# A change to a kernel

A Trainium2 kernel in Tile. Each change is traced through the code before it is run; then its result is given, and at the end why.

## The inputs

From the reference program:

~~~python
kernel_name = 'mk_decoder_postln_d2_seqx_r4_32e19d'
~~~

The reference program's inputs, by name, type and shape:

~~~text
x: float32 [32, 100, 256]
ctx_1024: float32 [32, 361, 256]
fside_BxSxS2_0: float32 [32, 100, 361]
L0_attn_w_qkv: float32 [768, 256]
L0_attn_b_qkv: float32 [768]
L0_attn_w_o: float32 [256, 256]
L0_attn_b_o: float32 [256]
L0_xattn_Wq: float32 [256, 256]
L0_xattn_bq: float32 [256]
L0_xattn_Wk: float32 [256, 256]
L0_xattn_bk: float32 [256]
L0_xattn_Wv: float32 [256, 256]
L0_xattn_bv: float32 [256]
L0_xattn_Wo: float32 [256, 256]
L0_xattn_bo: float32 [256]
L0_xattn_distance_scaling: float32 []
L0_ffn_weight: float32 [256, 256]
L0_ffn_ln_gamma: float32 [256]
L0_ffn_ln_beta: float32 [256]
L1_attn_Wq: float32 [16, 16]
L1_attn_Wk: float32 [16, 16]
L1_attn_Wv: float32 [16, 16]
L1_attn_W_out: float32 [256, 256]
L1_attn_b_out: float32 [256]
L1_xattn_Wq: float32 [256, 256]
L1_xattn_bq: float32 [256]
L1_xattn_Wk: float32 [256, 256]
L1_xattn_bk: float32 [256]
L1_xattn_Wv: float32 [256, 256]
L1_xattn_bv: float32 [256]
L1_xattn_Wo: float32 [256, 256]
L1_xattn_bo: float32 [256]
L1_ffn_Wg: float32 [256, 8]
L1_ffn_bg: float32 [8]
L1_ffn_W1: float32 [8, 256, 256]
L1_ffn_b1: float32 [8, 256]
L1_ffn_W2: float32 [8, 256, 256]
L1_ffn_b2: float32 [8, 256]
~~~

## The kernel

This version passes the check below.

~~~python
from contextlib import ExitStack
import numpy as np
import concourse.bass as bass
import concourse.tile as tile
from concourse import bass_isa, mybir
from concourse.masks import make_identity
from concourse._compat import with_exitstack
F32 = mybir.dt.float32
I32 = mybir.dt.int32
AF = mybir.ActivationFunctionType
ALU = mybir.AluOpType
AX = mybir.AxisListType
B, S, D, H, DH = 32, 100, 256, 16, 16
SK = 361
E = 8
P = 128
NC2 = D // P
NG = 4
KCH = [(0, 120), (120, 120), (240, 122)]
SLOTS = 5
GROUP = 4
ROW = D + 2
WROW = 2 * NC2 * D + NC2
PER_EXPERT = B * S // P
BLOCKS = PER_EXPERT + E - 1
BLOCKS_AT_MOST = E * PER_EXPERT + E - 1
FILLS = 23
NO_TOKEN = 1.0e6
LAYER = (0, SLOTS * B + 20)
LOWEST = -3.4028235e38
QB = 128.0
FFN_EPS = 1e-05
def head(g, j):
    return 8 * (g // 2) + 2 * j + g % 2
class Step:
    def __init__(self, scores, turn, sums):
        self.scores, self.turn, self.sums = scores, turn, sums
@with_exitstack
def decoder_kernel(ctx: ExitStack, tc: tile.TileContext, a: dict, out: bass.AP):
    nc = tc.nc
    const = ctx.enter_context(tc.tile_pool(name="const", bufs=1))
    state = ctx.enter_context(tc.tile_pool(name="state", bufs=1))
    x_all = state.tile([S, B, ROW], F32, name="x_all")
    xs = [x_all[:, b, :D] for b in range(B)]
    xnT = state.tile([P, NC2, B, S], F32, name="xnT")
    absmax = state.tile([P, B], F32, name="absmax")
    regions = tc.dram_tile([BLOCKS_AT_MOST * P, ROW], F32, name="regions")
    table = state.tile([P, 2, BLOCKS], I32, name="table")
    mhalf = const.tile([P, 1], F32, name="mhalf")
    nc.gpsimd.memset(mhalf, -0.5)
    def layer_norm_scale(pool, src, eps, kind, tag):
        n = src.shape[0]
        st = pool.tile([n, 6], F32, tag="ln_st", name=f"st_{tag}")
        nc.vector.bn_stats(st, src)
        mv = pool.tile([n, 2], F32, tag=f"ln_mv_{kind}", name=f"mv_{tag}")
        nc.vector.bn_aggr(mv, st)
        rs = pool.tile([n, 1], F32, tag=f"ln_rs_{kind}", name=f"rs_{tag}")
        nc.gpsimd.tensor_scalar_add(rs, mv[:, 1:2], eps)
        nc.gpsimd.tensor_tensor(rs, rs, mhalf[:n], ALU.pow)
        return mv[:, 0:1], rs
    def centre_and_scale(dst, src, scale):
        nc.vector.tensor_scalar(dst, src, scale[0], scale[1], ALU.subtract, ALU.mult)
    with ExitStack() as att:
        w1 = att.enter_context(tc.tile_pool(name="w1", bufs=1))
        w2 = att.enter_context(tc.tile_pool(name="w2", bufs=2))
        sm = att.enter_context(tc.tile_pool(name="sm", bufs=4))
        ps_s = att.enter_context(tc.tile_pool(name="ps_s", bufs=1, space=bass.MemoryType.PSUM))
        ps_r = att.enter_context(tc.tile_pool(name="ps_r", bufs=4, space=bass.MemoryType.PSUM))
        att.enter_context(tc.manual_schedule())
        def bank(tag):
            return ps_r.tile([P, 512], F32, tag="r", name=f"r_{tag}")
        def split(t, n):
            return t.rearrange("p (n s) -> p n s", n=n)
        nc.scalar.preload_act_table_set("natural_log_exp_and_others")
        ident = const.tile([P, P], F32, name="ident")
        make_identity(nc, ident)
        tiny = const.tile([P, 1], F32, name="tiny")
        nc.gpsimd.memset(tiny, 1e-09)
        nc.gpsimd.memset(absmax, 0.0)
        ids = const.tile([S, B], I32, name="ids")
        nc.gpsimd.iota(ids, [[S, B]], base=0, channel_multiplier=1)
        nc.vector.tensor_copy(x_all[:, :, D + 1], ids)
        no_token = const.tile([P, ROW], F32, name="no_token")
        nc.gpsimd.memset(no_token, 0.0)
        nc.gpsimd.memset(no_token[:, D + 1:], NO_TOKEN)
        c = {}
        def load(*names, eng=None):
            for n in names:
                c[n] = const.tile(list(a[n].shape), F32, name=f"c_{n}")
                (eng or nc.sync).dma_start(c[n], a[n])
        def load_row(*names, eng=None):
            for n in names:
                w = a[n].shape[1]
                c[n] = const.tile([P, w], F32, name=f"c_{n}")
                (eng or nc.sync).dma_start(c[n], a[n].to_broadcast([P, w]))
        nc.sync.dma_start(xs[0], a["x"][0])
        load("l0s_wq", "l0s_wk")
        load("parity", "l0s_bq", "l0s_bk", "l0s_bv", "l0x_bq", "l0x_bk", "l0x_bv", "l1x_bq", "l1x_bk", "l1x_bv",
             eng=nc.scalar)
        load("l0s_wv")
        load("l0s_wo", "l0x_wk", eng=nc.scalar)
        for b in range(1, 4):
            nc.sync.dma_start(xs[b], a["x"][b])
        load_row("l0s_bo", "dscale", "l0x_bo")
        load("l0x_wv", "l0x_wq")
        load("l0x_wo", "ffn_w", eng=nc.scalar)
        load_row("ffn_g", "ffn_b")
        def load_late():
            load("l1s_wq", "l1s_wk", "l1s_wv", "l1s_wo", "l1x_wq", "l1x_wk", "l1x_wv", "l1x_wo", "wg")
            load_row("l1s_bo", "l1x_bo", "bg", "rank", "base", "order")
            load("below")
        ndist = const.tile([P, 1], F32, name="ndist")
        nc.vector.tensor_scalar(ndist, c["dscale"], -1.0, None, ALU.mult)
        nc.vector.tensor_tensor(ndist, ndist, c["dscale"], ALU.min)
        def masked(scale, bias, name):
            sc = const.tile([P, 2], F32, name=f"{name}_scale")
            nc.vector.tensor_scalar(sc, c["parity"], scale, None, ALU.mult)
            if bias is None:
                return sc, None
            bs = const.tile([P, 2, NC2], F32, name=f"{name}_bias")
            for p in range(2):
                nc.vector.tensor_scalar(bs[:, p, :], bias, sc[:, p:p + 1], None, ALU.mult)
            return sc, bs
        qm = {("s", 0): masked(1.0 / 16.0, c["l0s_bq"], "qm_s0"), ("x", 0): masked(0.25, c["l0x_bq"], "qm_x0"),
              ("s", 1): masked(1.0 / 16.0, None, "qm_s1"), ("x", 1): masked(0.25, c["l1x_bq"], "qm_x1")}
        def fold_value_bias(n):
            wide = w1.tile([P, NC2, P], F32, tag="fold", name=f"fold_{n}")
            nc.vector.tensor_copy(wide, c[n + "_bv"].unsqueeze(2).to_broadcast([P, NC2, P]))
            ps = bank(f"fold_{n}")[:, :D]
            for k in range(NC2):
                nc.tensor.matmul(ps, lhsT=wide[:, k, :], rhs=c[n + "_wo"][:, k, :], start=(k == 0), stop=(k == NC2 - 1))
            nc.vector.tensor_tensor(c[n + "_bo"], ps, c[n + "_bo"], ALU.add)
        def pair(shape, name):
            return [w1.tile(shape, F32, name=f"{name}_{i}") for i in range(2)]
        v_self = pair([P, H, 32], "v_self")
        v_cross = pair([P, len(KCH), H, 32], "v_cross")
        pr_cross = pair([S, NG, SK + 1], "pr")
        for t in v_self:
            nc.gpsimd.memset(t[:, :, DH:], 1.0)
        for t in v_cross:
            nc.gpsimd.memset(t[:, :, :, DH:], 1.0)
        for t in pr_cross:
            nc.gpsimd.memset(t[:, :, SK:], 0.0)
        zero = const.tile([S, SK], F32, name="zero")
        nc.gpsimd.memset(zero, 0.0)
        def next_tile(tiles):
            tiles.append(tiles.pop(0))
            return tiles[-1]
        live = {}
        def transpose_rows(src, kind, tag, dst=None):
            ps = bank(f"x_{kind}{tag}")[:, :NC2 * S]
            for k in range(NC2):
                nc.tensor.transpose(ps[:, k * S:(k + 1) * S], src[:, k * P:(k + 1) * P], ident[:S, :S])
            if dst is None:
                dst = w2.tile([P, NC2, S], F32, tag=f"xT_{kind}", name=f"xT_{kind}{tag}")
            nc.scalar.copy(dst, split(ps, NC2))
            return dst
        def project(ps, w, srcT):
            for m in range(NC2):
                if len(w.shape) == 2:
                    nc.tensor.matmul(ps[:, m, :], lhsT=w, rhs=srcT[:, m, :], start=True, stop=True)
                    continue
                for k in range(NC2):
                    nc.tensor.matmul(ps[:, m, :], lhsT=w[:, k, m * P:(m + 1) * P], rhs=srcT[:, k, :],
                                     start=(k == 0), stop=(k == NC2 - 1))
        def mask_queries(ps, kind, l, tag):
            scale, bias = qm[kind, l]
            qz = w2.tile([P, 2, NC2, S], F32, tag=f"qz_{kind}", name=f"qz_{kind}_{tag}")
            for p in range(2):
                if bias is None:
                    nc.scalar.activation(qz[:, p], ps, AF.Identity, scale=scale[:, p:p + 1])
                else:
                    nc.vector.scalar_tensor_tensor(qz[:, p], ps, scale[:, p:p + 1],
                                                   bias[:, p, :].unsqueeze(2).to_broadcast([P, NC2, S]),
                                                   ALU.mult, ALU.add)
            return qz
        def score(dst, qz, kT, g, j):
            k, p = divmod(g, 2)
            rows = slice(32 * j, 32 * j + 32)
            nc.tensor.matmul(dst, lhsT=qz[rows, p, k, :], rhs=kT[rows, k, :], start=True, stop=True)
        def score_banks(tag):
            return ps_s.tile([P, NG, 512], F32, tag="s", name=f"sc_{tag}")
        def normalised(avs, tag):
            psn = bank(f"n_{tag}")[:S].rearrange("p (h r) -> p h r", r=32)
            for g in range(NG):
                nc.tensor.transpose(psn[:, g * NG:(g + 1) * NG, :].rearrange("p h r -> p (h r)"), avs[:, g, :], ident)
            rc = sm.tile([S, H], F32, tag="rc", name=f"rc_{tag}")
            nc.vector.reciprocal(rc, psn[:, :, DH])
            o = w2.tile([S, H, DH], F32, tag="o", name=f"o_{tag}")
            nc.vector.tensor_tensor(o, psn[:, :, :DH], rc.unsqueeze(2).to_broadcast([S, H, DH]), ALU.mult)
            return o
        def add_share(share, kind, b, tag):
            y = w2.tile([S, D], F32, tag=f"y_{kind}", name=f"y_{kind}{tag}")
            nc.gpsimd.tensor_tensor(y, xs[b], share[:S], ALU.add)
            return y
        def residual(oT, w_o, y, weight, kind, tag):
            pso = bank(f"o_{kind}{tag}")[:S, :D]
            for k in range(NC2):
                nc.tensor.matmul(pso, lhsT=oT[:, k, :], rhs=w_o[:, k, :], start=(k == 0), stop=(k == NC2 - 1))
            nc.vector.scalar_tensor_tensor(y, y, weight, pso, ALU.mult, ALU.add)
            return layer_norm_scale(sm, y, 1e-05, kind, f"{kind}{tag}")
        def self_step(l, b):
            t, tag = live[l, b], f"s{l}_{b}"
            def scores():
                sc = score_banks(tag)
                sg = sc[:S, :, :NG * S].rearrange("p j (g k) -> p j g k", k=S)
                for g in range(NG):
                    for j in range(NG):
                        score(sg[:, j, g, :], t["qz_s"], t["kT_s"], g, j)
                pr = w1.tile([S, NG, NG, S], F32, tag="prs", name=f"pr_{tag}")
                mx = sm.tile([S, NG, NG], F32, tag="mx", name=f"mx_{tag}")
                nc.vector.tensor_reduce(mx, sg, AX.X, ALU.max)
                def centre():
                    nc.vector.tensor_tensor(pr, sg, mx.unsqueeze(3).to_broadcast([S, NG, NG, S]), ALU.subtract)
                t["pr_s"] = pr
                return [centre]
            def turn(i):
                if i == 0:
                    t["pT_s"] = w1.tile([S, NG, NG, S], F32, tag="pTs", name=f"pT_{tag}")
                for g in ((0, 1), (2,), (3,))[i]:
                    pt = split(bank(f"t_{tag}_{g}")[:S, :NG * S], NG)
                    for j in range(NG):
                        nc.tensor.transpose(pt[:, j, :], t["pr_s"][:, j, g, :], ident[:S, :S])
                    nc.scalar.activation(t["pT_s"][:, g], pt, AF.Exp)
            def sums():
                av = split(bank(f"a_{tag}")[:, :NG * S], NG)
                for g in range(NG):
                    for j in range(NG):
                        nc.tensor.matmul(av[32 * j:32 * j + 32, g, :], lhsT=t["v_s"][:S, head(g, j), :],
                                         rhs=t["pT_s"][:, g, j, :], start=True, stop=True)
                t["av_s"] = w2.tile([P, NG, S], F32, tag="avs_s", name=f"avs_{tag}")
                nc.scalar.copy(t["av_s"], av)
            return Step(scores, turn, sums)
        def cross_step(l, b, g):
            t, tag = live[l, b], f"x{l}_{b}_{g}"
            def scores():
                sc = score_banks(tag)[:S, :, :SK]
                for j in range(NG):
                    score(sc[:, j, :], t["qz_x"], t["kT_x"], g, j)
                pr = t["pr_x", g] = next_tile(pr_cross)
                bias = zero if l else t["bias"]
                def centre(j):
                    def do():
                        mx = sm.tile([S, 1], F32, tag="mxx", name=f"mx_{tag}_{j}")
                        nc.vector.tensor_tensor_reduce(pr[:, j, :SK], sc[:, j, :], bias, 1.0, LOWEST, ALU.add, ALU.max, mx)
                        nc.gpsimd.tensor_tensor(pr[:, j, :SK], pr[:, j, :SK], mx.to_broadcast([S, SK]), ALU.subtract)
                    return do
                return [centre(j) for j in range(NG)]
            def turn(i):
                k0, n = KCH[i]
                if i == 0:
                    t["pT_x", g] = w2.tile([P, len(KCH), NG, S], F32, tag="pT", name=f"pT_{tag}")
                pt = split(bank(f"t_{tag}_{i}")[:, :NG * S], NG)
                for j in range(NG):
                    nc.tensor.transpose(pt[:n, j, :], t["pr_x", g][:, j, k0:k0 + n], ident[:S, :S])
                nc.scalar.activation(t["pT_x", g][:n, i], pt[:n], AF.Exp)
            def sums():
                if g == 0:
                    t["av_x"] = w2.tile([P, NG, S], F32, tag="avs_x", name=f"avs_{tag}")
                av = bank(f"a_{tag}")[:, :S]
                for i, (k0, n) in enumerate(KCH):
                    n = min(n, SK - k0)
                    for j in range(NG):
                        nc.tensor.matmul(av[32 * j:32 * j + 32, :], lhsT=t["v_x"][:n, i, head(g, j), :],
                                         rhs=t["pT_x", g][:n, i, j, :], start=(i == 0), stop=(i == len(KCH) - 1))
                nc.scalar.copy(t["av_x"][:, g, :], av)
            return Step(scores, turn, sums)
        plan, steps = {}, {}
        def at(slot, place, do):
            plan.setdefault((slot, place), []).append(do)
        def plan_batch(l, b):
            start = LAYER[l] + SLOTS * b
            early = LAYER[l] + (2 * b - 8 if b < 4 else SLOTS * (b - 4) + 2)
            t = live[l, b] = {}
            pre, sx = ("l0s", "l0x") if l == 0 else ("l1s", "l1x")
            tag = f"{l}_{b}"
            def keep(key, f):
                def do():
                    t[key] = f()
                return do
            def load_ctx():
                ct = w2.tile([P, NC2, SK], F32, tag="ctx", name=f"ctx_{tag}")
                nc.sync.dma_start(ct, a["ctxT"][b])
                return ct
            def load_dist():
                d = w2.tile([S, SK], F32, tag="dist", name=f"dist_{tag}")
                nc.sync.dma_start(d, a["dist"][b])
                return d
            def distance_bias():
                nc.scalar.activation(t["bias"], t["bias"], AF.Ln, bias=tiny[:S])
                nc.scalar.activation(t["bias"], t["bias"], AF.Identity, scale=ndist[:S])
            def clipped():
                xq = w2.tile([P, NC2, S], F32, tag="xq", name=f"xq_{b}")
                nc.vector.tensor_scalar(xq, xnT[:, :, b, :], xscale, QB - FFN_EPS, ALU.mult, ALU.min)
                nc.vector.tensor_scalar(xq, xq, -QB + FFN_EPS, None, ALU.max)
                return xq
            def feed_forward():
                psf = bank(f"f_{b}")[:S, :D]
                for k in range(NC2):
                    nc.tensor.matmul(psf, lhsT=t["xq"][:, k, :], rhs=wq[:, k, :], start=(k == 0), stop=(k == NC2 - 1))
                y = t["y_f"] = w2.tile([S, D], F32, tag="y_f", name=f"y_f{b}")
                nc.vector.scalar_tensor_tensor(y, psf, yscale[:S], xs[b], ALU.mult, ALU.add)
                return layer_norm_scale(sm, y, 1e-05, "f", f"f_{b}")
            def self_queries():
                t["qk"] = split(bank(f"qk_{tag}")[:, :4 * S], 4)
                project(t["qk"][:, :2, :], c[pre + "_wq"], t["xT"])
                t["qz_s"] = mask_queries(t["qk"][:, :2, :], "s", l, tag)
            def self_keys():
                ps = t["qk"][:, 2:, :]
                project(ps, c[pre + "_wk"], t["xT"])
                kT = t["kT_s"] = w2.tile([P, NC2, S], F32, tag="kT_s", name=f"kT_s{tag}")
                if l:
                    nc.scalar.copy(kT, ps)
                else:
                    for m in range(NC2):
                        nc.scalar.activation(kT[:, m, :], ps[:, m, :], AF.Identity, bias=c["l0s_bk"][:, m:m + 1])
            def self_values():
                w = c[pre + "_wv"]
                ps = bank(f"v_{tag}")[:S, :D]
                for k in range(NC2):
                    if len(w.shape) == 2:
                        nc.tensor.matmul(ps[:, k * P:(k + 1) * P], lhsT=t["xT"][:, k, :], rhs=w, start=True, stop=True)
                    else:
                        nc.tensor.matmul(ps, lhsT=t["xT"][:, k, :], rhs=w[:, k, :], start=(k == 0), stop=(k == NC2 - 1))
                v = next_tile(v_self)
                nc.scalar.copy(v[:S, :, :DH], ps.rearrange("p (h d) -> p h d", d=DH))
                return v
            def cross_queries():
                ps = split(bank(f"q_{tag}")[:, :NC2 * S], NC2)
                project(ps, c[sx + "_wq"], t["x2T"])
                return mask_queries(ps, "x", l, tag)
            def cross_keys(m):
                if m == 0:
                    t["kT_x"] = w2.tile([P, NC2, SK], F32, tag="kT_x", name=f"kT_x{tag}")
                ps = bank(f"k_{tag}_{m}")[:, :SK]
                for k in range(NC2):
                    nc.tensor.matmul(ps, lhsT=c[sx + "_wk"][:, k, m * P:(m + 1) * P], rhs=t["ctx"][:, k, :],
                                     start=(k == 0), stop=(k == NC2 - 1))
                nc.scalar.activation(t["kT_x"][:, m, :], ps, AF.Identity, bias=c[sx + "_bk"][:, m:m + 1])
            def cross_values(i):
                k0, n = KCH[i]
                n = min(n, SK - k0)
                if i == 0:
                    t["v_x"] = next_tile(v_cross)
                if i != 1:
                    t["psv"] = bank(f"v_{tag}_{i}")
                ps = t["psv"][:n, (i % 2) * D:(i % 2 + 1) * D]
                for k in range(NC2):
                    nc.tensor.matmul(ps, lhsT=t["ctx"][:, k, k0:k0 + n], rhs=c[sx + "_wv"][:, k, :],
                                     start=(k == 0), stop=(k == NC2 - 1))
                if i == 1:
                    nc.scalar.copy(t["v_x"][:n, 0:2, :, :DH],
                                   t["psv"][:n].rearrange("p (i h d) -> p i h d", i=2, d=DH))
                elif i == 2:
                    nc.scalar.copy(t["v_x"][:n, 2, :, :DH], ps.rearrange("p (h d) -> p h d", d=DH))
            def feed_forward_input():
                xn = t["xn"] = w2.tile([S, D], F32, tag="xn", name=f"xn_{b}")
                mean, rs = t["ln_n"]
                nc.vector.scalar_tensor_tensor(xn, xs[b], mean, c["ffn_g"][:S], ALU.subtract, ALU.mult)
                nc.vector.scalar_tensor_tensor(xn, xn, rs, c["ffn_b"][:S], ALU.mult, ALU.add)
                nc.vector.tensor_reduce(absmax[:S, b:b + 1], xn, AX.X, ALU.max, apply_absolute_value=True)
            def router():
                first, n = group_of(b)
                if b == first:
                    routed["logits"] = w2.tile([S, GROUP, E], F32, tag="logits", name=f"logits_{b}")
                ps = bank(f"l_{b}")[:S, :E]
                for k in range(NC2):
                    nc.tensor.matmul(ps, lhsT=t["x3T"][:, k, :], rhs=c["wg"][:, k, :], start=(k == 0), stop=(k == NC2 - 1))
                nc.vector.tensor_tensor(routed["logits"][:, b - first, :], ps, c["bg"][:S], ALU.add)
            def flat(o):
                return o.rearrange("p h d -> p (h d)")
            kv = start - 5
            if l and b < 2:
                kv = LAYER[l] - 18 + 2 * b
            at(kv - 5 if kv == start - 5 else kv - 2, 0, keep("ctx", load_ctx))
            if l == 0:
                if b > 3:
                    at(early - 10, 0, lambda: nc.sync.dma_start(xs[b], a["x"][b]))
                at(start - 7, 0, keep("bias", load_dist))
                at(start - 4, 3, distance_bias)
            else:
                at(early - 7, 2, keep("xq", clipped))
                at(early - 6, 1, keep("ln_f", feed_forward))
                at(early - 5, 1, lambda: centre_and_scale(xs[b], t["y_f"], t["ln_f"]))
            at(early - 4, 0, keep("xT", lambda: transpose_rows(xs[b], "s", tag)))
            at(early - 3, 0, self_queries)
            at(early - 3, 1, self_keys)
            at(early - 2, 1, keep("v_s", self_values))
            steps[early] = self_step(l, b)
            at(early, 0, keep("y_s", lambda: add_share(c[pre + "_bo"], "s", b, tag)))
            at(early + 1, 0, keep("o_s", lambda: normalised(t["av_s"], f"s{tag}")))
            at(early + 1, 3, keep("oT_s", lambda: transpose_rows(flat(t["o_s"]), "os", tag)))
            at(early + 2, 2, keep("ln_s", lambda: residual(t["oT_s"], c[pre + "_wo"], t["y_s"], 1.0 if l else 2.0, "s", tag)))
            at(early + 3, 2, lambda: centre_and_scale(xs[b], t["y_s"], t["ln_s"]))
            at(start - 4, 0, keep("x2T", lambda: transpose_rows(xs[b], "x", tag)))
            at(start - 4, 2, keep("qz_x", cross_queries))
            at(kv, 2, lambda: cross_keys(0))
            at(kv + 1, 1, lambda: cross_keys(1))
            at(kv + 2, 2, lambda: cross_values(0))
            at(kv + 2, 3, lambda: cross_values(1))
            at(kv + 3, 1, lambda: cross_values(2))
            for g in range(NG):
                steps[start + (0, 1, 3, 4)[g]] = cross_step(l, b, g)
            at(start + 5, 0, keep("y_x", lambda: add_share(c[sx + "_bo"], "x", b, tag)))
            at(start + 5, 2, keep("o_x", lambda: normalised(t["av_x"], f"x{tag}")))
            at(start + 6, 0, keep("oT_x", lambda: transpose_rows(flat(t["o_x"]), "ox", tag)))
            at(start + 7, 1, keep("ln_x", lambda: residual(t["oT_x"], c[sx + "_wo"], t["y_x"], 1.0, "x", tag)))
            at(start + 8, 1, lambda: centre_and_scale(xs[b], t["y_x"], t["ln_x"]))
            if l == 0:
                at(start + 8, 2, keep("ln_n", lambda: layer_norm_scale(sm, xs[b], 0.001, "n", f"n_{b}")))
                at(start + 9, 3, feed_forward_input)
                at(start + 11, 3, lambda: transpose_rows(t["xn"], "n", tag, dst=xnT[:, :, b, :]))
            else:
                at(start + 9, 0, keep("x3T", lambda: transpose_rows(xs[b], "m", tag)))
                at(start + 10, 1, router)
                first, n = group_of(b)
                if b == first + n - 1:
                    at(start + 10, 3, lambda: probabilities(first, n))
                    at(start + 11, 3, lambda: places(first, n))
                    for i in range(n):
                        at(start + 12 + i, 1, lambda i=i: send(first + i))
        routed = {}
        ones = const.tile([S, P], F32, name="ones")
        nc.gpsimd.memset(ones, 1.0)
        sofar = const.tile([S, E], F32, name="sofar")
        nc.gpsimd.memset(sofar, 0.0)
        row = const.tile([S, B], F32, name="row")
        place = const.tile([S, B], I32, name="place")
        def group_of(b):
            if b == B - 1:
                return b, 1
            first = b // GROUP * GROUP
            return first, min(GROUP, B - 1 - first)
        def over_experts(t):
            return t.unsqueeze(2).to_broadcast([S, t.shape[1], E])
        def probabilities(first, n):
            lg = routed["logits"][:, :n, :]
            col = sm.tile([S, GROUP], F32, tag="col", name=f"col_{first}")[:, :n]
            nc.vector.tensor_reduce(col, lg, AX.X, ALU.max)
            nc.vector.tensor_tensor(lg, lg, over_experts(col), ALU.subtract)
            nc.scalar.activation(lg, lg, AF.Exp)
            nc.vector.tensor_reduce(col, lg, AX.X, ALU.add)
            nc.vector.reciprocal(col, col)
            nc.vector.tensor_tensor(lg, lg, over_experts(col), ALU.mult)
            top = x_all[:, first:first + n, D]
            nc.vector.tensor_reduce(top, lg, AX.X, ALU.max)
            hot = routed["hot"] = w2.tile([S, GROUP, E], F32, tag="hot", name=f"hot_{first}")[:, :n, :]
            nc.vector.tensor_tensor(hot, lg, over_experts(top), ALU.is_equal)
            nc.vector.tensor_tensor(hot, hot, c["rank"][:S].unsqueeze(1).to_broadcast([S, n, E]), ALU.mult)
            nc.vector.tensor_reduce(col, hot, AX.X, ALU.max)
            nc.vector.tensor_tensor(hot, hot, over_experts(col), ALU.is_equal)
        def places(first, n):
            hot = routed["hot"]
            ahead = w2.tile([S, GROUP, E], F32, tag="ahead", name=f"ahead_{first}")[:, :n, :]
            for i in range(n):
                nc.vector.tensor_copy(ahead[:, i, :], sofar)
                nc.vector.tensor_tensor(sofar, sofar, hot[:, i, :], ALU.add)
            ps = bank(f"p_{first}")[:S, :n * E]
            for k, (w, v) in enumerate(((c["below"], hot), (ones[:, :S], ahead))):
                nc.tensor.matmul(ps, lhsT=w, rhs=v.rearrange("p g e -> p (g e)"), start=(k == 0), stop=(k == 1))
            ps = ps.rearrange("p (g e) -> p g e", e=E)
            nc.vector.tensor_tensor(ahead, ps, c["base"][:S].unsqueeze(1).to_broadcast([S, n, E]), ALU.add)
            nc.vector.tensor_tensor(ahead, ahead, hot, ALU.mult)
            nc.vector.tensor_reduce(row[:, first:first + n], ahead, AX.X, ALU.add)
        def scatter(group, **kw):
            i = nc.gpsimd.indirect_dma_start(in_offset=None, **kw).ins
            tc.declare_no_dep(i, group=group, reason="every token has a row of its own")
            tc.add_to_no_dep_group(group, i)
        def send(b):
            nc.gpsimd.tensor_copy(place[:, b:b + 1], row[:, b:b + 1])
            scatter("regions", out=regions, out_offset=bass.IndirectOffsetOnAxis(ap=place[:, b:b + 1], axis=0),
                    in_=x_all[:, b, :])
        def fill(i):
            n = BLOCKS_AT_MOST // FILLS
            nc.sync.dma_start(regions[i * n * P:(i + 1) * n * P].rearrange("(p r) w -> p r w", p=P),
                              no_token.unsqueeze(1).to_broadcast([P, n, ROW]))
        def block_table():
            ps = bank("counts")[:, :E]
            nc.tensor.matmul(ps, lhsT=ones, rhs=sofar, start=True, stop=True)
            full = w1.tile([P, E, B], F32, tag="full", name="full")
            nc.vector.tensor_tensor(full[:, :, :PER_EXPERT], ps.unsqueeze(2).to_broadcast([P, E, PER_EXPERT]),
                                    c["order"][:, :PER_EXPERT].unsqueeze(1).to_broadcast([P, E, PER_EXPERT]), ALU.is_gt)
            n = sm.tile([P, E], F32, tag="tb_n", name="tb_n")
            nc.vector.tensor_reduce(n, full[:, :, :PER_EXPERT], AX.X, ALU.add)
            upto = sm.tile([P, E], F32, tag="tb_upto", name="tb_upto")
            nc.vector.tensor_copy(upto[:, 0:1], n[:, 0:1])
            for e in range(1, E):
                nc.vector.tensor_tensor(upto[:, e:e + 1], upto[:, e - 1:e], n[:, e:e + 1], ALU.add)
            nc.vector.tensor_scalar(upto, upto, float(P), None, ALU.mult)
            nc.vector.tensor_scalar(n, n, -float(P), float(B * S), ALU.mult, ALU.add)
            past = w1.tile([P, BLOCKS, E], F32, tag="past", name="past")
            nc.vector.tensor_tensor(past, c["order"].unsqueeze(2).to_broadcast([P, BLOCKS, E]),
                                    upto.unsqueeze(1).to_broadcast([P, BLOCKS, E]), ALU.is_ge)
            col = sm.tile([P, BLOCKS], F32, tag="tb_col", name="tb_col")
            nc.vector.tensor_reduce(col, past, AX.X, ALU.add)
            nc.vector.tensor_scalar(table[:, 1, :], col, float(E - 1), None, ALU.min)
            nc.vector.tensor_tensor(past, past, n.unsqueeze(1).to_broadcast([P, BLOCKS, E]), ALU.mult)
            nc.vector.tensor_reduce(col, past, AX.X, ALU.add)
            nc.vector.tensor_tensor(table[:, 0, :], col, c["order"], ALU.add)
        def run_slots():
            slots = [s for s, _ in plan]
            for s in range(min(slots), max(slots) + 1):
                def side(place):
                    for do in plan.get((s, place), ()):
                        do()
                ahead, nxt, now = (steps.get(s + d) for d in (2, 1, 0))
                centre = ahead.scores() if ahead else []
                for do in centre[:2]:
                    do()
                side(0)
                for do in centre[2:]:
                    do()
                for i in range(3):
                    if nxt:
                        nxt.turn(i)
                    if i < 2:
                        side(i + 1)
                if now:
                    now.sums()
                side(3)
        small = {n: const.tile([P, k], F32, name=n) for n, k in (("wq", NC2 * D), ("beta", 1), ("thr", 2), ("asum", 1),
                                                                ("gmax", 1), ("gamma", 1), ("xscale", 1), ("yscale", 1))}
        wq = small["wq"].rearrange("p (k d) -> p k d", k=NC2)
        beta, thr, asum, gmax, gamma, xscale, yscale = (small[n] for n in ("beta", "thr", "asum", "gmax", "gamma",
                                                                           "xscale", "yscale"))
        def round_weights():
            nc.vector.tensor_reduce(asum, c["ffn_w"], AX.XY, ALU.add, apply_absolute_value=True)
            nc.gpsimd.partition_all_reduce(beta, asum, P, bass_isa.ReduceOp.add)
            nc.vector.tensor_scalar(beta, beta, 1.0 / (D * D), None, ALU.mult)
            nc.vector.tensor_scalar(thr[:, 0:1], beta, FFN_EPS, 0.5, ALU.add, ALU.mult)
            nc.vector.tensor_scalar(thr[:, 1:2], thr[:, 0:1], -1.0, None, ALU.mult)
            nc.vector.tensor_scalar(wq, c["ffn_w"], thr[:, 1:2], None, ALU.is_lt)
            nc.vector.scalar_tensor_tensor(wq, c["ffn_w"], thr[:, 0:1], wq, ALU.is_gt, ALU.subtract)
        def scale_of_all():
            nc.vector.tensor_reduce(gmax, absmax, AX.X, ALU.max)
            nc.gpsimd.partition_all_reduce(gamma, gmax, P, bass_isa.ReduceOp.max)
            nc.vector.reciprocal(xscale, gamma)
            nc.vector.tensor_scalar(xscale, xscale, QB, None, ALU.mult)
            nc.vector.tensor_scalar(yscale, gamma, beta, 1.0 / QB, ALU.mult, ALU.mult)
        fold_value_bias("l0s")
        nc.vector.tensor_scalar(c["l0s_bo"], c["l0s_bo"], 0.5, None, ALU.mult)
        fold_value_bias("l0x")
        for l in range(2):
            for b in range(B):
                plan_batch(l, b)
        at(2, 0, load_late)
        for i in range(FILLS):
            at(SLOTS * (i + 5), 3, lambda i=i: fill(i))
        at(14, 3, round_weights)
        at(18, 3, lambda: fold_value_bias("l1x"))
        at(SLOTS * B + 4, 3, scale_of_all)
        run_slots()
        block_table()
    with ExitStack() as moe:
        mw = moe.enter_context(tc.tile_pool(name="mw", bufs=1))
        m2 = moe.enter_context(tc.tile_pool(name="m2", bufs=2))
        m4 = moe.enter_context(tc.tile_pool(name="m4", bufs=4))
        ps_m = moe.enter_context(tc.tile_pool(name="ps_m", bufs=2, space=bass.MemoryType.PSUM))
        moe.enter_context(tc.manual_schedule())
        b2 = mw.tile([P, E, D], F32, name="b2")
        nc.sync.dma_start(b2, a["b2"].to_broadcast([P, E * D]).rearrange("p (e d) -> p e d", e=E))
        y_all = mw.tile([P, BLOCKS, D], F32, name="y_all")
        to_all = mw.tile([P, BLOCKS], I32, name="to_all")
        blocks = [{} for _ in range(BLOCKS)]
        def load_block(i):
            t = blocks[i]
            first = nc.values_load(table[0:1, 0, i:i + 1], engines=(mybir.EngineType.SP,), min_val=0,
                                   max_val=(BLOCKS_AT_MOST - 1) * P)
            t["e"] = nc.values_load(table[0:1, 1, i:i + 1], engines=(mybir.EngineType.SP, mybir.EngineType.DVE),
                                    min_val=0, max_val=E - 1)
            t["x"] = m4.tile([P, ROW], F32, tag="xb", name=f"xb_{i}")
            nc.sync.dma_start(t["x"], regions[bass.ds(first, P), :])
            t["w"] = m4.tile([P, WROW], F32, tag="wb", name=f"wb_{i}")
            nc.sync.dma_start(t["w"], a["experts"][bass.ds(t["e"], 1)].rearrange("o p n -> (o p) n"))
        def turn_block(i):
            t = blocks[i]
            ps = ps_m.tile([P, NC2, P], F32, tag="t", name=f"bt_{i}")
            for k in range(NC2):
                nc.tensor.transpose(ps[:, k, :], t["x"][:, k * P:(k + 1) * P], ident)
            t["xT"] = m2.tile([P, NC2, P], F32, tag="bxT", name=f"bxT_{i}")
            nc.scalar.copy(t["xT"], ps)
        def first_layer(i):
            t = blocks[i]
            ps = ps_m.tile([P, NC2, P], F32, tag="h", name=f"bh_{i}")
            t["hT"] = m2.tile([P, NC2, P], F32, tag="bhT", name=f"bhT_{i}")
            for m in range(NC2):
                for k in range(NC2):
                    nc.tensor.matmul(ps[:, m, :], lhsT=t["w"][:, k * D + m * P:k * D + (m + 1) * P], rhs=t["xT"][:, k, :],
                                     start=(k == 0), stop=(k == NC2 - 1))
            for m in range(NC2):
                nc.scalar.activation(t["hT"][:, m, :], ps[:, m, :], AF.Gelu, bias=t["w"][:, 2 * NC2 * D + m:2 * NC2 * D + m + 1])
        def second_layer(i):
            t = blocks[i]
            ps = ps_m.tile([P, D], F32, tag="o", name=f"bo_{i}")
            for m in range(NC2):
                nc.tensor.matmul(ps, lhsT=t["hT"][:, m, :], rhs=t["w"][:, (NC2 + m) * D:(NC2 + m + 1) * D],
                                 start=(m == 0), stop=(m == NC2 - 1))
            nc.vector.tensor_copy(to_all[:, i:i + 1], t["x"][:, D + 1:])
            y = t["y"] = y_all[:, i, :]
            nc.vector.tensor_tensor(y, ps, b2[:, bass.ds(t["e"], 1), :].rearrange("p o d -> p (o d)"), ALU.add)
            nc.vector.scalar_tensor_tensor(y, y, t["x"][:, D:D + 1], t["x"][:, :D], ALU.mult, ALU.add)
            t["ln"] = layer_norm_scale(m4, y, 1e-05, "b", f"b_{i}")
        def store_block(i):
            t = blocks[i]
            centre_and_scale(t["y"], t["y"], t["ln"])
            scatter("out", out=out.rearrange("b s d -> (b s) d"),
                    out_offset=bass.IndirectOffsetOnAxis(ap=to_all[:, i:i + 1], axis=0), in_=t["y"],
                    bounds_check=B * S - 1, oob_is_err=False)
        for i in range(-3, BLOCKS + 1):
            for f, d in ((load_block, 3), (turn_block, 2), (first_layer, 1), (second_layer, 0), (store_block, -1)):
                if 0 <= i + d < BLOCKS:
                    f(i + d)
def _rows(w):
    return np.ascontiguousarray(w.reshape(NC2, P, -1).transpose(1, 0, 2))
def _bias_rows(v):
    return v.reshape(NC2, P).T
def _by_group(w):
    return w.reshape(H, DH, -1)[[head(g, j) for g in range(NG) for j in range(NG)]].reshape(D, -1)
def _diagonal(w):
    t = np.zeros((8, DH, 8, DH), np.float32)
    for h in range(8):
        t[h, :, h, :] = w.T
    return t.reshape(P, P)
def _laid_out(i):
    a = {}
    a["x"] = i["x"]
    a["ctxT"] = i["ctx_1024"].reshape(B, SK, NC2, P).transpose(0, 3, 2, 1)
    a["dist"] = i["fside_BxSxS2_0"]
    a["dscale"] = i["L0_xattn_distance_scaling"].reshape(1, 1)
    w, v = i["L0_attn_w_qkv"], i["L0_attn_b_qkv"]
    a["l0s_wq"], a["l0s_wk"], a["l0s_wv"] = _rows(w[:D].T), _rows(w[D:2 * D].T), _rows(w[2 * D:].T)
    a["l0s_bq"], a["l0s_bk"], a["l0s_bv"] = (_bias_rows(t) for t in (v[:D], v[D:2 * D], _by_group(v[2 * D:])))
    a["l0s_wo"], a["l0s_bo"] = _rows(_by_group(i["L0_attn_w_o"].T)), i["L0_attn_b_o"].reshape(1, D)
    for n, k, t in (("l0x", "L0_xattn_", True), ("l1x", "L1_xattn_", False)):
        wq, wk, wv, wo = (i[k + f"W{c}"].T if t else i[k + f"W{c}"] for c in "qkvo")
        a[n + "_wq"], a[n + "_wk"], a[n + "_wv"] = _rows(wq), _rows(wk), _rows(wv)
        a[n + "_bq"], a[n + "_bk"] = _bias_rows(i[k + "bq"]), _bias_rows(i[k + "bk"])
        a[n + "_bv"] = _bias_rows(_by_group(i[k + "bv"]))
        a[n + "_wo"], a[n + "_bo"] = _rows(_by_group(wo)), i[k + "bo"].reshape(1, D)
    a["ffn_w"] = _rows(i["L0_ffn_weight"])
    a["ffn_g"], a["ffn_b"] = i["L0_ffn_ln_gamma"].reshape(1, D), i["L0_ffn_ln_beta"].reshape(1, D)
    a["l1s_wq"], a["l1s_wk"] = _diagonal(i["L1_attn_Wq"]), _diagonal(i["L1_attn_Wk"])
    a["l1s_wv"] = _diagonal(i["L1_attn_Wv"])
    a["l1s_wo"], a["l1s_bo"] = _rows(_by_group(i["L1_attn_W_out"].T)), i["L1_attn_b_out"].reshape(1, D)
    a["wg"], a["bg"] = _rows(i["L1_ffn_Wg"]), i["L1_ffn_bg"].reshape(1, E)
    w = (i[f"L1_ffn_{n}"].reshape(E, NC2, P, D).transpose(0, 2, 1, 3).reshape(E, P, NC2 * D) for n in ("W1", "W2"))
    a["experts"] = np.concatenate([*w, i["L1_ffn_b1"].reshape(E, NC2, P).transpose(0, 2, 1)], axis=2)
    a["b2"] = i["L1_ffn_b2"].reshape(1, E * D)
    a["parity"] = np.stack([np.arange(P) // DH % 2 == p for p in range(2)], 1).astype(np.float32)
    a["rank"] = np.arange(E, 0, -1, dtype=np.float32).reshape(1, E)
    a["base"] = (B * S * np.arange(E, dtype=np.float32)).reshape(1, E)
    a["order"] = (P * np.arange(BLOCKS, dtype=np.float32)).reshape(1, BLOCKS)
    a["below"] = np.triu(np.ones((S, S), np.float32), 1)
    return {n: np.ascontiguousarray(t) for n, t in a.items()}
def kernel(**inputs):
    import concourse.bacc as bacc
    from concourse.bass_utils import run_bass_kernel_spmd
    nc = bacc.Bacc("TRN2", target_bir_lowering=False, num_devices=1)
    laid = _laid_out({n: np.asarray(t) for n, t in inputs.items()})
    aps = {n: nc.dram_tensor(f"in_{n}_dram", t.shape, F32, kind="ExternalInput").ap() for n, t in laid.items()}
    out = nc.dram_tensor("out_0_dram", (B, S, D), F32, kind="ExternalOutput").ap()
    with tile.TileContext(nc) as tc:
        decoder_kernel(tc, aps, out)
    r = run_bass_kernel_spmd(nc, [{f"in_{n}_dram": t for n, t in laid.items()}], core_ids=[0])
    return r.results[0]["out_0_dram"]
~~~

## The check

Each version is built for the chip and then run in the instruction-level simulator with its race detector on. The run must end, and the outputs must be finite and agree with the reference within bounds. A version can fail by a data race, a semaphore race, a deadlock, NaN or inf, wrong values, a read of memory that it has not written, or a refusal by the build. The simulator fills memory that was never written with NaN and refuses most reads of bytes that still belong to an earlier tile. Tile gives a tile its slot at its first write; tiles of one tag take their slots in the order in which the code first writes them, while other ready work may be reordered; a deadlock over slots is found when the kernel is built.

## Change 1, to the kernel above

~~~diff
--- before.py
+++ after.py
@@ -302,28 +302,26 @@
                 nc.vector.scalar_tensor_tensor(y, psf, yscale[:S], xs[b], ALU.mult, ALU.add)
                 return layer_norm_scale(sm, y, 1e-05, "f", f"f_{b}")
             def self_queries():
-                t["qk"] = split(bank(f"qk_{tag}")[:, :4 * S], 4)
-                project(t["qk"][:, :2, :], c[pre + "_wq"], t["xT"])
-                t["qz_s"] = mask_queries(t["qk"][:, :2, :], "s", l, tag)
+                ps = split(bank(f"q_{tag}")[:, :NC2 * S], NC2)
+                project(ps, c[pre + "_wq"], t["xT"])
+                t["qz_s"] = mask_queries(ps, "s", l, tag)
+                if l:
+                    t["kT_s"] = t["xT"]
             def self_keys():
-                ps = t["qk"][:, 2:, :]
-                project(ps, c[pre + "_wk"], t["xT"])
+                ps = split(bank(f"k_{tag}")[:, :NC2 * S], NC2)
+                project(ps, c["l0s_wk"], t["xT"])
                 kT = t["kT_s"] = w2.tile([P, NC2, S], F32, tag="kT_s", name=f"kT_s{tag}")
-                if l:
-                    nc.scalar.copy(kT, ps)
-                else:
-                    for m in range(NC2):
-                        nc.scalar.activation(kT[:, m, :], ps[:, m, :], AF.Identity, bias=c["l0s_bk"][:, m:m + 1])
+                for m in range(NC2):
+                    nc.scalar.activation(kT[:, m, :], ps[:, m, :], AF.Identity, bias=c["l0s_bk"][:, m:m + 1])
             def self_values():
-                w = c[pre + "_wv"]
-                ps = bank(f"v_{tag}")[:S, :D]
-                for k in range(NC2):
-                    if len(w.shape) == 2:
-                        nc.tensor.matmul(ps[:, k * P:(k + 1) * P], lhsT=t["xT"][:, k, :], rhs=w, start=True, stop=True)
-                    else:
-                        nc.tensor.matmul(ps, lhsT=t["xT"][:, k, :], rhs=w[:, k, :], start=(k == 0), stop=(k == NC2 - 1))
                 v = next_tile(v_self)
-                nc.scalar.copy(v[:S, :, :DH], ps.rearrange("p (h d) -> p h d", d=DH))
+                src = xs[b]
+                if l == 0:
+                    src = bank(f"v_{tag}")[:S, :D]
+                    for k in range(NC2):
+                        nc.tensor.matmul(src, lhsT=t["xT"][:, k, :], rhs=c["l0s_wv"][:, k, :], start=(k == 0),
+                                         stop=(k == NC2 - 1))
+                nc.scalar.copy(v[:S, :, :DH], src.rearrange("p (h d) -> p h d", d=DH))
                 return v
             def cross_queries():
                 ps = split(bank(f"q_{tag}")[:, :NC2 * S], NC2)
@@ -384,10 +382,11 @@
                 at(early - 5, 1, lambda: centre_and_scale(xs[b], t["y_f"], t["ln_f"]))
             at(early - 4, 0, keep("xT", lambda: transpose_rows(xs[b], "s", tag)))
             at(early - 3, 0, self_queries)
-            at(early - 3, 1, self_keys)
+            if l == 0:
+                at(early - 3, 1, self_keys)
             at(early - 2, 1, keep("v_s", self_values))
             steps[early] = self_step(l, b)
-            at(early, 0, keep("y_s", lambda: add_share(c[pre + "_bo"], "s", b, tag)))
+            at(early if b < 4 else early - 2, 0, keep("y_s", lambda: add_share(c[pre + "_bo"], "s", b, tag)))
             at(early + 1, 0, keep("o_s", lambda: normalised(t["av_s"], f"s{tag}")))
             at(early + 1, 3, keep("oT_s", lambda: transpose_rows(flat(t["o_s"]), "os", tag)))
             at(early + 2, 2, keep("ln_s", lambda: residual(t["oT_s"], c[pre + "_wo"], t["y_s"], 1.0 if l else 2.0, "s", tag)))
@@ -513,11 +512,9 @@
                 for i in range(3):
                     if nxt:
                         nxt.turn(i)
-                    if i < 2:
-                        side(i + 1)
+                    side(i + 1)
                 if now:
                     now.sums()
-                side(3)
         small = {n: const.tile([P, k], F32, name=n) for n, k in (("wq", NC2 * D), ("beta", 1), ("thr", 2), ("asum", 1),
                                                                 ("gmax", 1), ("gamma", 1), ("xscale", 1), ("yscale", 1))}
         wq = small["wq"].rearrange("p (k d) -> p k d", k=NC2)
@@ -537,6 +534,14 @@
             nc.vector.reciprocal(xscale, gamma)
             nc.vector.tensor_scalar(xscale, xscale, QB, None, ALU.mult)
             nc.vector.tensor_scalar(yscale, gamma, beta, 1.0 / QB, ALU.mult, ALU.mult)
+        def fold_heads():
+            ps = bank("fold_q")[:, :P]
+            nc.tensor.matmul(ps, lhsT=c["l1s_wq"], rhs=c["l1s_wk"], start=True, stop=True)
+            nc.scalar.copy(c["l1s_wq"], ps)
+            ps = split(bank("fold_v"), NC2)
+            for k in range(NC2):
+                nc.tensor.matmul(ps[:, k, :], lhsT=c["l1s_wv"], rhs=c["l1s_wo"][:, k, :], start=True, stop=True)
+            nc.scalar.copy(c["l1s_wo"], ps)
         fold_value_bias("l0s")
         nc.vector.tensor_scalar(c["l0s_bo"], c["l0s_bo"], 0.5, None, ALU.mult)
         fold_value_bias("l0x")
@@ -548,6 +553,7 @@
             at(SLOTS * (i + 5), 3, lambda i=i: fill(i))
         at(14, 3, round_weights)
         at(18, 3, lambda: fold_value_bias("l1x"))
+        at(22, 3, fold_heads)
         at(SLOTS * B + 4, 3, scale_of_all)
         run_slots()
         block_table()
@@ -555,6 +561,7 @@
         mw = moe.enter_context(tc.tile_pool(name="mw", bufs=1))
         m2 = moe.enter_context(tc.tile_pool(name="m2", bufs=2))
         m4 = moe.enter_context(tc.tile_pool(name="m4", bufs=4))
+        m8 = moe.enter_context(tc.tile_pool(name="m8", bufs=8))
         ps_m = moe.enter_context(tc.tile_pool(name="ps_m", bufs=2, space=bass.MemoryType.PSUM))
         moe.enter_context(tc.manual_schedule())
         b2 = mw.tile([P, E, D], F32, name="b2")
@@ -564,13 +571,14 @@
         blocks = [{} for _ in range(BLOCKS)]
         def load_block(i):
             t = blocks[i]
+            why = "the table's rows and experts are within these bounds for any counts"
             first = nc.values_load(table[0:1, 0, i:i + 1], engines=(mybir.EngineType.SP,), min_val=0,
-                                   max_val=(BLOCKS_AT_MOST - 1) * P)
+                                   max_val=(BLOCKS_AT_MOST - 1) * P, skip_runtime_bounds_check_because=why)
             t["e"] = nc.values_load(table[0:1, 1, i:i + 1], engines=(mybir.EngineType.SP, mybir.EngineType.DVE),
-                                    min_val=0, max_val=E - 1)
-            t["x"] = m4.tile([P, ROW], F32, tag="xb", name=f"xb_{i}")
+                                    min_val=0, max_val=E - 1, skip_runtime_bounds_check_because=why)
+            t["x"] = m8.tile([P, ROW], F32, tag="xb", name=f"xb_{i}")
             nc.sync.dma_start(t["x"], regions[bass.ds(first, P), :])
-            t["w"] = m4.tile([P, WROW], F32, tag="wb", name=f"wb_{i}")
+            t["w"] = m8.tile([P, WROW], F32, tag="wb", name=f"wb_{i}")
             nc.sync.dma_start(t["w"], a["experts"][bass.ds(t["e"], 1)].rearrange("o p n -> (o p) n"))
         def turn_block(i):
             t = blocks[i]
@@ -606,8 +614,8 @@
             scatter("out", out=out.rearrange("b s d -> (b s) d"),
                     out_offset=bass.IndirectOffsetOnAxis(ap=to_all[:, i:i + 1], axis=0), in_=t["y"],
                     bounds_check=B * S - 1, oob_is_err=False)
-        for i in range(-3, BLOCKS + 1):
-            for f, d in ((load_block, 3), (turn_block, 2), (first_layer, 1), (second_layer, 0), (store_block, -1)):
+        for i in range(-6, BLOCKS + 1):
+            for f, d in ((load_block, 6), (turn_block, 2), (first_layer, 1), (second_layer, 0), (store_block, -1)):
                 if 0 <= i + d < BLOCKS:
                     f(i + d)
 def _rows(w):
@@ -619,7 +627,7 @@
 def _diagonal(w):
     t = np.zeros((8, DH, 8, DH), np.float32)
     for h in range(8):
-        t[h, :, h, :] = w.T
+        t[h, :, h, :] = w
     return t.reshape(P, P)
 def _laid_out(i):
     a = {}
@@ -639,8 +647,7 @@
         a[n + "_wo"], a[n + "_bo"] = _rows(_by_group(wo)), i[k + "bo"].reshape(1, D)
     a["ffn_w"] = _rows(i["L0_ffn_weight"])
     a["ffn_g"], a["ffn_b"] = i["L0_ffn_ln_gamma"].reshape(1, D), i["L0_ffn_ln_beta"].reshape(1, D)
-    a["l1s_wq"], a["l1s_wk"] = _diagonal(i["L1_attn_Wq"]), _diagonal(i["L1_attn_Wk"])
-    a["l1s_wv"] = _diagonal(i["L1_attn_Wv"])
+    a["l1s_wq"], a["l1s_wk"], a["l1s_wv"] = (_diagonal(i[f"L1_attn_W{c}"]) for c in "qkv")
     a["l1s_wo"], a["l1s_bo"] = _rows(_by_group(i["L1_attn_W_out"].T)), i["L1_attn_b_out"].reshape(1, D)
     a["wg"], a["bg"] = _rows(i["L1_ffn_Wg"]), i["L1_ffn_bg"].reshape(1, E)
     w = (i[f"L1_ffn_{n}"].reshape(E, NC2, P, D).transpose(0, 2, 1, 3).reshape(E, P, NC2 * D) for n in ("W1", "W2"))
~~~

### Trace

**Step 1. The hunks.**
- a. `self_queries`, `self_keys`: separate PSUM banks (tag "r", 4 slots); in layer 1 `t["kT_s"] = t["xT"]` (tag `xT_s`, `w2`, 2 slots).
- b. `self_values`: layer 1 copies `xs[b]` into `v_self`.
- c. Plan: `self_keys` only for `l == 0`; `y_s` moves to `early - 2` for b ≥ 4.
- d. `run_slots`: `side(3)` moves before `now.sums()`.
- e. `fold_heads` at (22, 3) overwrites `l1s_wq` and `l1s_wo`.
- f. Pool `m8` takes `xb`, `wb`; loads run 6 blocks ahead; bounds checks skipped.
- g. `_diagonal` drops the transpose.

**Step 2. Query and key fold.** The old diagonal block was Wqᵀ as `lhsT`, so `project` gave q = Wq x per head, likewise k = Wk x, and the score was x_qᵀ Wqᵀ Wk x_k. The new blocks are Wq and Wk. `matmul(ps, lhsT=c["l1s_wq"], rhs=c["l1s_wk"])` gives M = Wqᵀ Wk. `project` with M as `lhsT` gives q' = Mᵀ x_q, and q'·x_k = x_qᵀ M x_k, the same score. M is block diagonal over 16 rows, so `parity` still selects one head. Layer 1 has no key bias. The scores agree.

**Step 3. Value fold.** Old values: `lhsT=xT, rhs=Wvᵀ`, so v = x Wvᵀ, then o · wo. New: o' is the weighted sum of raw x, and (o' Wvᵀ) wo needs Wvᵀ wo. `lhsT=c["l1s_wv"]` is diag(Wv), whose transpose times `wo[:, k, :]` is exactly that. Does `_by_group` disturb it? It permutes whole 16-row heads, and every head has the same Wv, so no. `src.rearrange("p (h d) -> p h d")` keeps natural head order, as `head(g, j)` expects.

**Step 4. `fold_heads` operands and timing.** `split(bank("fold_v"), NC2)` is [128, 2, 256], 512 fp32, one bank, matching `l1s_wo` [128, 2, 256]. Each matmul has `start=True, stop=True`. The Trainium skill, "PSUM — Partial Sum Buffer", states that such a matmul clears the written-bits but leaves data; no group stays open here, so the k = 0 half survives. The weights are loaded at slot 2; the first layer-1 use is `early - 3` = 180 − 8 − 3 = 169. Slot 22 lies between. Both banks are read by `nc.scalar.copy` at once; the copies overwrite tiles that the matmuls read, a dependency Tile tracks.

**Step 5. Does the longer life of `xT` exhaust tag `xT_s`?** Scores of `steps[early]` are traced at the top of slot `early - 2`. Layer 1: early = 172, 174, 176, 178 for b = 0..3, 182, 187 for b = 4, 5. `xT` is written at (early − 4, 0): 168, 170, 172, 174, 178. The last read of xT(0) is the scores at the top of slot 170; xT(2) takes its slot at 172. xT(1) is read at the top of 172; xT(3) comes at 174. xT(4) at 178 follows xT(2)'s read at 174. Later batches are 5 apart. Two slots suffice.

**Step 6. Is `xs[b]` right when `self_values` reads it?** Layer 1: written by `centre_and_scale` at (early − 5, 1), read at (early − 2, 1), overwritten at (early + 3, 2). It is the same value as `xT` holds. A ScalarE copy from SBUF to SBUF in fp32 is legal. `next_tile(v_self)`: v(0) at 170, v(1) at 172, v(2) at (174, 1), while sums of batch 0 run at slot 172. The ones in `[:, :, DH:]` are untouched.

**Step 7. `y_s` earlier.** Tag `y_s` has 2 slots and lives until (early + 3, 2). Layer 1: y(2) 176 to 179, y(3) 178 to 181, y(4) now at (180, 0), y(5) at 185. y(4) needs y(2)'s slot, last read at (179, 2): free. y(4) is last read at (185, 2) and y(5) takes y(3)'s slot. y(6) at 190 follows 185. For b < 4: y(2) at (176, 0) follows y(0)'s read at (175, 2); y(3) at 178 follows (177, 2). Layer 0 is the same less 180. `xs[b]` is loaded at `early - 10` in layer 0 and final at `early - 5` in layer 1, both before `early - 2`. `l0s_bo` is folded before the slots run.

**Step 8. `side(3)` before `sums`.** What sits at place 3, and does it need the same slot's sums?
- `oT_s` (early + 1, 3) reads `o_s` from place 0. Tag `o` is shared with `o_x`, written (start + 5, 2), read (start + 6, 0); `sums` touches no `o`.
- `cross_values(1)` at (kv + 2, 3) = start − 3 copies into `v_x[:, 0:2]`. The tile was last read by batch b − 2, whose last sums are at start − 10 + 4 = start − 6. In layer 1, kv + 2 = 164 and 166 for b = 0, 1. Layer-0 batches 30 and 31 have last sums at 154 and 159. Batch 2 writes at 187, after batch 0's last sums at 184. No write precedes a read of the old values.
- `distance_bias` (start − 4, 3) feeds `centre` at start − 2 onward.
- `feed_forward_input`, the `xnT` transpose, `probabilities`, `places`, `fill`, `round_weights`, `scale_of_all` and the folds read no `av` tile.

**Step 9. PSUM tag "r".** The only banks that outlive their function are `psv` and, formerly, `qk`. `psv` is allocated at (kv + 2, 2); then `turn(2)` takes one bank; then `side(3)` finishes it. Previously `sums` also came between, so the span shrank. Other entries at place 2 or 3 of slot start − 3: `residual` of self batch b + 3 at early + 2 = 5(b − 1) + 4 = start − 1, no clash; `oT_s` at start − 2; the `xnT` transpose at 5b' + 11 ≡ 1, while start − 3 ≡ 2 mod 5. In the early batches at most a couple more banks intervene, each released at once. Four slots hold.

**Step 10. Expert stage.** `xb` and `wb` of block j are loaded at i = j − 6 and last read in `second_layer` at i = j. At trip i the load of i + 6 is traced before `second_layer(i)`, so blocks i..i + 6 are live: 7 of 8 slots. First trip i = −6 loads block 0; i = 25 loads block 31. `store_block` reads neither tile.

Registers: `t["e"]` on VectorE now lives over 7 blocks instead of 4; `first` is used at once. The Trainium skill does not say how many registers an engine offers, so the count cannot be closed from the printed lines; seven values is a small demand. The keyword `skip_runtime_bounds_check_because` is defined outside the printed lines. Bounds: `table[:, 1]` is clamped by `min` with 7; `table[:, 0]` is at most 31·128 + 8·3200 − 128·Σn with Σn ≥ 25, so 26368 = 206·128.

Space per partition after `att` closes: `m8` 8·(1032 + 4104) ≈ 41 KiB; `b2` 8, `y_all` 32, `m2` 4; `state` 33,024 + 25,600 bytes ≈ 58; `const` about 17 weights of 2 KiB, 7 rows of 1 KiB and small tiles, roughly 50. The total is near 195 KiB against about 208. The attention stage gains nothing.

**Step 11. Weighing.** The folds reproduce the old products, and every slot count holds. The open points are the builder's keyword, register count and a space margin of about 13 KiB, none shown failing. The riskiest new access is the read of `t["xT"]` as keys at slot early − 2, closed by `at(early - 4, 0, keep("xT", ...))` with two slots and batches at least 2 slots apart. The forecast is a pass.

Verdict before the run: it passes the check (chance of passing: 77 in 100).

### Result

The version passed the check.

## Why change 1 passed

A near version deadlocked:

~~~text
DeadlockException: Deadlock detected!
Tile y_s0_2_441 (needed by I-442, InstTensorTensor from kernel.py::194) is waiting for a slot of tag 'y_s' of pool 'w2' (bufs=2); all of that tag's slots are held by y_s0_0_259, y_s0_1_332.
Tile ctx_0_2_814 (needed by I-815, InstDMACopy from kernel.py::283) is waiting for a slot of tag 'ctx' of pool 'w2' (bufs=2); all of that tag's slots are held by ctx_0_0_257, ctx_0_1_482.
If the tiles on a line above must be live at the same time, raise bufs= for their tag or give some of them another tag.
  line 669, in kernel: with tile.TileContext(nc) as tc:
~~~

From that version to this one:

~~~diff
--- before.py
+++ after.py
@@ -387,5 +387,5 @@
             at(early - 2, 1, keep("v_s", self_values))
             steps[early] = self_step(l, b)
-            at(early - 2, 0, keep("y_s", lambda: add_share(c[pre + "_bo"], "s", b, tag)))
+            at(early if b < 4 else early - 2, 0, keep("y_s", lambda: add_share(c[pre + "_bo"], "s", b, tag)))
             at(early + 1, 0, keep("o_s", lambda: normalised(t["av_s"], f"s{tag}")))
             at(early + 1, 3, keep("oT_s", lambda: transpose_rows(flat(t["o_s"]), "os", tag)))
~~~

The tightest place is tag `y_s` in `w2` (2 slots). A `y_s` tile lives from `add_share` until `centre_and_scale(xs[b], t["y_s"], t["ln_s"])` at (early + 3, 2).

The first four batches are 2 slots apart: in layer 0, early = −8, −6, −4, −2. With `at(early if b < 4 else early - 2, 0, ...)`, batch 2 writes at (−4, 0), after batch 0's last read at (−5, 2). From b = 4 the spacing allows `early - 2`: batch 4 writes at (0, 0), after batch 2's read at (−1, 2).

The near version used `early - 2` for all batches. Batches 0, 1 and 2 wrote at −10, −8 and −6, so three tiles were live before (−5, 2). The message names this: `y_s0_2_441` waits while `y_s0_0_259` and `y_s0_1_332` hold both slots. The cycle is likely on GpSimd: under `manual_schedule` the stalled add at (−6, 0) precedes batch 0's `layer_norm_scale` at (−6, 2), which the releasing read needs. The `ctx` line is likely a consequence, since the passing version has the same `ctx` plan.

The rule comes from the code and the message: under `manual_schedule`, live tiles of a tag must not exceed `bufs` in traced order where the releasing read needs work that its engine issues behind the stalled first write. That deadlock arose at build time, so no program existed. This version on a chip: not run.

The trace in hindsight. Step 7 decided it: its count put y(2) at (176, 0) after y(0)'s read at (175, 2), which is the `b < 4` guard. Step 11 ranked the `xT` read as riskiest, while the near run shows `y_s` was the tight tag. Step 5 is false in "the longer life of `xT`": before the change `self_values` read `t["xT"]` at (early − 2, 1), later than the scores at the top of slot early − 2, so in layer 1 the life of `xT` did not grow; the slot count in that step is right.

Step 10 is false in "about 17 weights of 2 KiB": there are 15, counting `wq`, so `const` is about 43 KiB and the total near 185, not 195. The margin in Step 11 is then about 23 KiB, not 13.

Step 9 omitted `fold_heads` at (22, 3), batch 5's start − 3; it runs after `cross_values(1)`, so the finding stands. Its early-batch bank count was a guess.

Step 10 rested on unprinted lines for the keyword and registers; the build accepting the kernel settles both, and space.

To carry over. When a tile's first write moves earlier in a hand-ordered slot plan, count the live tiles of its tag against `bufs` separately for the closely spaced opening batches and for the steady state, from first write to last read.
